# A change to a kernel

A Trainium2 kernel in raw Bass. Each change is traced through the code before it is run; then its result is given, and at the end why.

## The inputs

From the reference program:

~~~python
kernel_name = 'mk_seq_preln_d2_jaxref_r4_e1b466'
~~~

The reference program's inputs, by name, type and shape:

~~~text
L0_attn_x: float32 [1, 2048, 512]
L0_attn_W_xproj: float32 [96, 512]
L0_attn_W_dt: float32 [512, 64]
L0_attn_b_dt: float32 [512]
L0_attn_A_log: float32 [512, 16]
L0_attn_D_param: float32 [512]
L0_ffn_SU_ug: float32 [512]
L0_ffn_SU_dp: float32 [2048]
L0_ffn_Wscale_ug: float32 [4096]
L0_ffn_Wscale_dp: float32 [512]
L0_ffn_W_up: float32 [2048, 512]
L0_ffn_W_gate: float32 [2048, 512]
L0_ffn_W_down: float32 [512, 2048]
L1_attn_W_in: float32 [2048, 512]
L1_attn_conv_w: float32 [1024, 1024]
L1_attn_W_x: float32 [160, 1024]
L1_attn_W_dt: float32 [1024, 128]
L1_attn_b_dt: float32 [1024]
L1_attn_D: float32 [1024]
L1_attn_W_out: float32 [512, 1024]
L1_ffn_gate_w: float32 [64, 512]
L1_ffn_wg: float32 [64, 512, 192]
L1_ffn_wu: float32 [64, 512, 192]
L1_ffn_wd: float32 [64, 192, 512]
~~~

## The kernel

This version passes the check below. Parts that the changes do not touch are left out, as marked.

~~~python
import numpy as np
T, D = 2048, 512
P = 128
CH = 512
NCH = T // CH
TT = CH // P
KT = D // P
NS = 16
R = 64
F0 = 2048
M0 = F0 // P
HALF = M0 // 2
I1 = 1024
M1 = I1 // P
E, TOPK, CAP, FE = 64, 8, 128, 192
FH = FE // 2
# ... lines 17 to 19 left out
EPS = 1e-5
# ... lines 21 to 27 stand in the diff
    odd = np.zeros((n, n), np.int64)
# ... lines 29 to 32 left out
def build(nc, a):
# ... lines 34 to 40 left out
    sem = lambda n: top.enter_context(nc.semaphore(n))
    def wait(eng, s, v):
        if not (isinstance(v, int) and v <= 0):
            eng.wait_ge(s, v)
    def sb(ctx, name, shape, dt=fp32):
        return ctx.enter_context(nc.sbuf_tensor(name, shape, dt))
# ... lines 47 to 67 left out
    with top:
        S_const = sem("constants_ready")
# ... lines 70 to 73 left out
        bank = [top.enter_context(nc.psum_tensor(f"bank{i}", [P, 512], fp32)) for i in range(8)]
# ... lines 75 to 83 left out
        A = ExitStack()
        with A:
            n1, n2, n3, n4 = (Norm(n, A) for n in ("n1", "n2", "n3", "n4"))
# ... lines 87 to 94 left out
            su_dp, wsg, wsu = (vec[:, o + i * M0:o + (i + 1) * M0] for i in range(3))
            an = sb(A, "an", [P, KT, NS])
# ... lines 97 to 104 stand in the diff
            minus_one = sb(A, "minus_one", [P, 1])
            with ExitStack() as prep_only:
# ... lines 107 to 109 left out
                raw_d = sb(prep_only, "raw_d", [P, 2, M0 * P])
                wsdp = sb(prep_only, "wsdp", [P, D])
# ... lines 112 to 118 stand in the diff
            act8 = sb(A, "act8", [P, 2, HALF, CH], f32r)
# ... lines 120 to 126 stand in the diff
            spr = sb(A, "spr", [P, KT, CH])
            spc = sb(A, "spc", [P, 2, CH])
            with ExitStack() as scan_only:
                bx = sb(scan_only, "bx", [P, KT, CH])
                hc = sb(scan_only, "hc", [P, KT, CH])
            gate = sb(A, "gate", [P, KT, E])
            before_f = sb(A, "before_f", [P, P])
            before = sb(A, "before", [P, P], bf16)
# ... lines 135 to 145 left out
            PB, PC, dA, PF = bank[0], bank[1], bank[2:4], bank[4:8]
            HB = bank[0:4]
# ... lines 148 to 155 left out
            S_ring = [sem(f"ring_in{i}") for i in range(RING)]; S_dk = sem("down_block_used")
            S_an = sem("decay_rates"); S_cs = sem("scales_ready"); S_st0 = sem("state_zeroed")
            S_xd = sem("xdbl_mm"); S_hi = sem("xdbl_hi"); S_h2 = sem("xdbl_split"); S_dt = sem("dt_mm")
            S_abs = sem("sp_abs"); S_exp = sem("sp_exp"); S_ln = sem("sp_ln"); S_rel = sem("sp_relu")
            S_sp = sem("sp_corrected"); S_ro = sem("sp_one_added"); S_rs = sem("sp_rounded"); S_co = sem("sp_rest"); S_dl = sem("delta_ready"); S_u = sem("u_ready"); S_yi = sem("y_init")
            S_bb = sem("b_bcast"); S_cb = sem("c_bcast"); S_dA = sem("dA_ready"); S_bm = sem("bx_made")
# ... lines 162 to 168 stand in the diff
            S_sct = [sem("rows_out0"), sem("rows_out1")]
            RS = 17
            HEAD = 5
# ... lines 172 to 195 stand in the diff
            prep_at = {place: (i // 4, i % 4) for i, place in enumerate(prep_places)}
            fold_at = {state_at(0, 12 + m, 1): (0, m) for m in range(KT)} | {state_at(1, 1 + m, 1): (1, m) for m in range(KT)}
            FOLDS, PLAINS = 2 * KT, 2 * M1
            plain_at = {state_at(1, 5, 1) + 3 * i // 2: i for i in range(PLAINS)}
            borrowed_b, borrowed_c = {}, {}
            for c in range(NCH):
                for t in range(TT):
# ... lines 203 to 210 left out
                    if c + 1 < NCH:
                        bank_of[c, 5 + t // 2] = ("scan_T", c + 1, t)
# ... lines 213 to 221 stand in the diff
                    return S_x1, TT * c + i + 1
                if what == "ffn_T":
                    return n2.lo, TT * c + i + 1
                if what == "mixer_T":
                    return n3.lo, TT * c + i + 1
                if what == "scan_T":
                    return n1.xT, TT * c + i + 1
# ... lines 229 to 254 stand in the diff
                    gate_up = a["w_all"].rearrange("(t w) p (k s c) -> w t p k s c", w=3, k=KT, s=2)
                    down_ffn = a["w_all"][0:3 * M0].rearrange("(x m w) p (s g c) -> w m s g p x c", x=4, m=4, w=3, s=2, g=4)[2]
# ... lines 257 to 308 left out
                        r = 3 * tile_of(h, j) + ("gate", "up", "down").index(kind)
# ... lines 310 to 341 left out
                                load_conv(1)
# ... lines 343 to 357 stand in the diff
                        if pos == state_at(1, 4, 0):
# ... lines 359 to 393 left out
                def _(pe):
                    def transposes(n, i, t, b, src):
                        pe.wait_ge(n.xn, i + 1)
                        for k in range(KT):
                            last = nc.tensor.transpose(b[:, k * P:(k + 1) * P], src[:, k * P:(k + 1) * P], ident[:, :])
                        last.then_inc(n.tp, 1)
                    def ring_ready(q):
                        i = number_of_quantum[q]
# ... lines 402 to 413 stand in the diff
                                    pe.wait_ge(n2.lo, TT * (c + 1))
                                if j == 0 and kind_of_half == "mixer":
                                    pe.wait_ge(n3.lo, TT * (c + 1))
                                if j >= 2:
                                    pe.wait_ge(S_hg, i - 1)
                                elif h:
                                    pe.wait_ge(S_de, TT * h - 2 + 2 * j)
# ... lines 421 to 427 stand in the diff
                                last = nc.tensor.matmul(b[:, :], w[:, k, 1, :], x[:, 0, k, :], start=False, stop=(k == KT - 1))
                            last.then_inc(S_g if kind == "gate" else S_up, 1)
                            return
                        w = w.rearrange("p (s h) -> p s h", s=2)
# ... lines 432 to 445 stand in the diff
                        if kinds[i] == "u":
# ... lines 447 to 449 left out
                        wait(pe, S_pl, 4 * (i - 1) + m + 1)
                        for k in range(4):
                            x = raw_u[:, g % 2, k, :] if kinds[i] == "u" else \
                                rawd.rearrange("p (x m h) -> p x m h", x=4, m=4)[:, :, k, :]
                            last = nc.tensor.matmul(PF[m][:, :], had[:, 0 if H4[m][k] > 0 else 1, :], x,
# ... lines 455 to 488 left out
                    def y_transposes(c, t, b):
                        pe.wait_ge(S_ya, NS * (c + 1))
                        for k in range(KT):
                            last = nc.tensor.transpose(b[:, k * P:(k + 1) * P], y[c % 2][:, k, t * P:(t + 1) * P], ident[:, :])
                        last.then_inc(S_yT, 1)
                    def xdbl(c, b):
                        pe.wait_ge(n1.xT, TT * c + TT)
                        for k in range(KT):
                            last = nc.tensor.matmul(b[:, :], wxp[:, k, :], y[c % 2][:, k, :], start=(k == 0), stop=(k == KT - 1))
# ... lines 498 to 501 left out
                    def borrowed(c, n):
                        for b, lent in ((PC, borrowed_c), (PB, borrowed_b)):
                            if (c, n) not in lent:
                                continue
                            what, of, i = lent[c, n]
                            if b is PC:
                                wait(pe, S_cm, NS * c + n)
                            else:
                                pe.wait_ge(S_bm, NS * c + n + 1)
# ... lines 511 to 528 stand in the diff
                        for k in range(KT):
                            dt(0, k, HB[(k + 1) % 4])
# ... lines 531 to 534 left out
                    def states(c):
                        for n in range(NS):
# ... lines 537 to 548 left out
                            side(state_at(c, n, 3))
                    def mixer_T(c, t):
# ... lines 551 to 561 stand in the diff
                    def logits(i):
                        pe.wait_ge(n4.xT, i + 1)
                        if i:
                            pe.wait_ge(S_ex, i)
                            pe.wait_ge(S_r, RS * (i - 1) + 2)
                        else:
                            pe.wait_ge(S_sm, 16 * 4)
                        for k in range(KT):
                            last = nc.tensor.matmul(HB[2][:, 0:E], x4T[:, k, :], gate[:, k, :], start=(k == 0), stop=(k == KT - 1))
# ... lines 571 to 580 left out
                    for pos in range(DRAIN, LAST):
                        if pos == DRAIN + 4:
                            pe.wait_ge(n3.lo, TT * 3)
                            for t in range(TT):
# ... lines 585 to 591 stand in the diff
                        for i, base in enumerate(route_at):
# ... lines 593 to 599 left out
                                route_T(i)
                        side(pos)
# ... lines 602 to 615 stand in the diff
                        act.wait_ge(S_pmm, 4 * i + m + 1)
                        if kinds[i] == "u":
                            wait(act, S_su[m], 32 * g)
                            nc.scalar.activation(staged_u[:, 0, m, :], PF[m][:, :], ACT.Copy, scale=su_ug[:, m:m + 1]).then_inc(S_ph, 1)
                        else:
                            wait(act, S_sd[m % 2], 32 * (2 * g + m // 2))
                            nc.scalar.activation(staged_d[:, m % 2, 0, :], PF[m][:, :], ACT.Copy).then_inc(S_ph, 1)
# ... lines 623 to 628 left out
                    def side(pos):
# ... lines 630 to 637 left out
                        for h, kind, j in quanta_at.get(pos - 2, ()):
                            if kind == "up":
                                gated_hi(h, j)
# ... lines 641 to 646 stand in the diff
                                             ACT.Copy).then_inc(n.xT, 1)
                    def split_x(c, b):
                        act.wait_ge(S_xd, c + 1)
                        nc.scalar.activation(dtr, b[0:R, :], ACT.Copy)
                        nc.scalar.activation(xdr[c % 2][:, :], b[:, :], ACT.Copy).then_inc(S_hi, 1)
# ... lines 652 to 667 left out
                    def y_init(c):
                        act.wait_ge(S_u, c + 1)
                        for k in range(KT):
                            last = nc.scalar.activation(y[c % 2][:, k, :], y[c % 2][:, k, :], ACT.Copy, scale=dpar[:, k:k + 1])
                        last.then_inc(S_yi, 1)
                    def decay(c, n, k):
                        i = KT * (NS * c + n) + k
                        act.wait_ge(S_dl, c + 1)
                        wait(act, S_sc, i - 1)
                        nc.scalar.activation(dA[k % 2][:, :], dl[c % 2][:, k, :], ACT.Exp, scale=an[:, k, n:n + 1]).then_inc(S_dA, 1)
                    def borrowed(c, n):
                        for b, lent in ((PC, borrowed_c), (PB, borrowed_b)):
                            if (c, n) not in lent:
# ... lines 681 to 689 stand in the diff
                                split_x(of, b)
                            elif what == "dt":
                                softplus_exp(of, i, b)
                    def normed(n, c, t, dst):
                        act.wait_ge(n.nb, c + 1)
                        nc.scalar.activation(dst, xall[:, c, t, :], ACT.Identity, bias=n.nbt[:, t:t + 1],
                                             scale=n.rst[:, t:t + 1]).then_inc(n.xn, 1)
                    def norms(c, n, m):
                        if c >= 1:
# ... lines 699 to 717 stand in the diff
                        side(1)
                        split_x(0, HB[0])
# ... lines 720 to 768 left out
                    act.wait_ge(S_const, 1)
# ... lines 770 to 772 left out
                    for pos in range(DRAIN, LAST):
                        side(pos)
# ... lines 775 to 790 stand in the diff
                        for i, base in enumerate(route_at):
# ... lines 792 to 794 left out
                def _(dve):
                    def stats(n, t, src):
                        nc.vector.bn_stats(n.st6[:, t, :], src[:, t, :]).then_inc(n.bn, 1)
                    def aggregate(n, c):
                        dve.wait_ge(S_const, 1)
                        dve.wait_ge(n.bn, TT * (c + 1))
                        for t in range(TT):
                            last = nc.vector.bn_aggr(n.mvt[:, t, :], n.st6[:, t, :])
                        last.then_inc(n.mv, 1)
                        dve.wait_ge(n.mv, c + 1)
                        nc.vector.tensor_scalar(n.ngt[:, :], n.mvt[:, :, 0], -1.0, None, ALU.mult).then_inc(n.ng, 1)
                    def split_lo(n, i, t, b, dst):
                        dve.wait_ge(n.xT, i + 1)
# ... lines 808 to 823 stand in the diff
                            dve.wait_ge(S_dm, TT * h + t + 1)
                            if prior is None:
                                dve.wait_ge(S_x1, TT * (c + 1))
                            else:
                                dve.wait_ge(S_de, TT * prior + t + 1)
                            nc.vector.tensor_tensor(xall[:, c, t, :], xall[:, c, t, :], PF[t][:, :], ALU.add).then_inc(S_de, 1)
# ... lines 830 to 841 left out
                    def fold_lo(half, m):
                        i = KT * half + m
                        dve.wait_ge(S_mh, i + 1)
                        wait(dve, S_ms[i % 2], 32 * (i // 2))
                        nc.vector.tensor_tensor(fst[:, i % 2, 1, :], PF[m][:, :], fst[:, i % 2, 0, :].bitcast(fp32),
                                                ALU.subtract).then_inc(S_fl, 1)
                    def side(pos):
                        if pos - 1 in prep_at:
                            prep_lo(*prep_at[pos - 1])
# ... lines 851 to 859 stand in the diff
                        nc.vector.tensor_tensor(xdr[c % 2][96:P, :], b[96:P, :], xdr[c % 2][96:P, :].bitcast(fp32), ALU.subtract).then_inc(S_h2, 1)
                    def first_softplus():
                        for k in range(KT):
                            dve.wait_ge(S_exp, k + 1)
                            dve.wait_ge(S_rel, k + 1)
                            wait(dve, S_sp, k - 1)
# ... lines 866 to 882 left out
                    def borrowed(c, n):
                        for b, lent in ((PC, borrowed_c), (PB, borrowed_b)):
                            if (c, n) not in lent:
                                continue
                            what, of, i = lent[c, n]
# ... lines 888 to 896 stand in the diff
                        dve.wait_ge(S_de, TT * (half_of["ffn", m, 1] + 1))
# ... lines 898 to 900 left out
                    def scan_stats(c):
                        dve.wait_ge(S_x[c], 16)
                        for t in range(TT):
                            stats(n1, t, xall[:, c])
                        aggregate(n1, c)
# ... lines 906 to 912 stand in the diff
# ... lines 913 to 1030 left out
                    for pos in range(DRAIN, LAST):
                        side(pos)
                        if pos == DRAIN + 11:
                            dve.wait_ge(S_sm, 16 * 4)
                            nc.vector.memset(ones[:, :], 1.0)
# ... lines 1036 to 1045 stand in the diff
                                x1_added(c, t, HB[t])
# ... lines 1047 to 1053 stand in the diff
                        for i, base in enumerate(route_at):
                            if pos == base + 3:
# ... lines 1056 to 1062 stand in the diff
                            if pos == base + 1:
                                route(i, 0)
                @block.gpsimd
                def _(pool):
                    def add(c, n):
                        i = NS * c + n
                        pool.wait_ge(S_cm, i + 1)
                        wait(pool, S_ya, i)
# ... lines 1071 to 1079 stand in the diff
                    def side(pos):
# ... lines 1081 to 1086 stand in the diff
                            pool.wait_ge(S_rawd, 16 * (g + 1))
                            v = rawd.rearrange("p (m h) -> p m h", m=M0)
                            nc.gpsimd.tensor_tensor(v, v, wsdp[:, g * P:(g + 1) * P].unsqueeze(1).to_broadcast([P, M0, P]), ALU.mult).then_inc(S_wsc, 1)
# ... lines 1090 to 1111 left out
                    def softplus_sum(c):
                        pool.wait_ge(S_ln, c + 1)
                        pool.wait_ge(S_sp, KT * (c + 1))
                        nc.gpsimd.tensor_tensor(dl[c % 2][:, :, :], dl[c % 2][:, :, :], spr[:, :, :], ALU.add).then_inc(S_dl, 1)
                    def states(c):
                        for n in range(NS):
                            for m in range(4):
                                side(state_at(c, n, m))
                                if state_at(c, n, m) - 1 in plain_at:
# ... lines 1121 to 1127 stand in the diff
                                        norm_rstd(pool, n1, c + 1)
# ... lines 1129 to 1149 left out
                    for pos in range(DRAIN, LAST):
# ... lines 1151 to 1157 stand in the diff
                                for k in (2 * (pos - base - 6), 2 * (pos - base - 6) + 1):
                                    rows_out(i, k)
                            if pos == base:
                                t = i % TT
                                pool.wait_ge(S_const, 1)
# ... lines 1163 to 1168 left out
        C = ExitStack()
        with C:
# ... lines 1171 to 1179 left out
            tok = sb(C, "tok", [P, SLOTS], u32)
            CX, CG, CHT, CO = bank[0:2], bank[2:4], bank[4:6], bank[6:8]
# ... lines 1182 to 1272 left out
                    def tanh(q, i):
                        e = SLOTS * q + i
                        act.wait_ge(S_gm, e + 1)
                        wait(act, S_h, e - 1)
                        nc.scalar.activation(te[:, i % 2, :], CG[i % 2][:, 0:FE], ACT.Tanh, scale=0.5).then_inc(S_et, 1)
# ... lines 1278 to 1295 left out
                    def gated(q, i):
                        e = SLOTS * q + i
                        dve.wait_ge(S_xe[i], 16 * (q + 1))
                        wait(dve, S_ys, e - SLOTS + 1)
                        if not (isinstance(q, int) and q == 0):
                            dve.wait_ge(S_add[i % 2], 16 * (2 * q + i // 2 - 1))
                        nc.vector.tensor_scalar(wsc[:, i:i + 1], xe[:, i, ds(D + e, 1)], 0.5, None, ALU.mult)
                        nc.vector.tensor_copy(tok[:, i:i + 1], xe[:, i, ROW - 1:ROW]).then_inc(S_ws, 1)
                        dve.wait_ge(S_et, e + 1)
                        nc.vector.scalar_tensor_tensor(out=te[:, i % 2, :], in0=te[:, i % 2, :], scalar=1.0, in1=CG[i % 2][:, 0:FE],
                                                       op0=ALU.add, op1=ALU.mult).then_inc(S_eg, 1)
                        wait(dve, S_ht, e - 1)
                        dve.wait_ge(S_eg, e + 1)
                        nc.vector.tensor_tensor(he[:, i % 2, :], te[:, i % 2, :], CG[i % 2][:, FE:2 * FE], ALU.mult).then_inc(S_h, 1)
# ... lines 1310 to 1374 left out
~~~

## The check

Each version is built for the chip and then run in the instruction-level simulator with its race detector on. The run must end, and the outputs must be finite and agree with the reference within bounds. A version can fail by a data race, a semaphore race, a deadlock, NaN or inf, wrong values, a read of memory that it has not written, or a refusal by the build. The simulator fills memory that was never written with NaN and refuses most reads of bytes that still belong to an earlier tile. The race detector takes semaphore waits and drains, with what follows from them, as order. Queue order serves between TensorE's matmuls and transposes, except in the row-tile case below; on another engine it does not order a compute instruction's write after an earlier compute instruction's read, whatever the distance. It also counts as data races, when nothing orders them, two engines on one PSUM bank and 32-partition quadrant, reads included; two matmuls from different row tiles of one tiling mode into one bank and quadrant; and two Pool instructions in which different Q7 cores both read or both write the same 16 partitions, the cores being counted from each operand's start partition. A wait on an engine's compute instruction covers its earlier compute instructions. Most reads of SBUF or PSUM bytes last written under another tensor's name are refused, padding included.

## Change 1, to the kernel above

~~~diff
--- before.py
+++ after.py
@@ -21,7 +21,9 @@
 M2 = M0 + M1
 RING = 6
 SLOTS = 4
-HALVES = [(kind, c, part) for c in range(NCH) for kind, part in (("ffn", 0), ("ffn", 1), ("mixer", 0))]
+FFN = [[("ffn", c, part, HALF * part, HALF) for part in range(2)] for c in range(NCH)]
+MIX = [[("mixer", c, part, 4 * part, 4) for part in range(2)] for c in range(NCH - 1)] + [[("mixer", NCH - 1, 0, 0, M1)]]
+HALVES = FFN[0] + [h for c in range(2, NCH + 1) for h in MIX[c - 2][:1] + FFN[c - 1] + MIX[c - 2][1:]] + MIX[NCH - 1]
 def hadamard(n):
     i = np.arange(n)
     v = i[:, None] & i[None, :]
@@ -97,8 +99,8 @@
             gsh = sb(A, "gsh", [P, M2])
             cs = sb(A, "cs", [P, M2])
             state = sb(A, "state", [P, KT, NS])
-            xnt = sb(A, "xnt", [P, 2, D])
-            dtr = xnt[0:R, 0, :]
+            dtr = sb(A, "dtr", [R, CH])[:, :]
+            ups = sb(A, "ups", [P, 2, CH])
             xdr = [sb(A, f"xdr{i}", [P, CH], f32r) for i in range(2)]
             th = sb(A, "th", [P, 2, CH])
             one = sb(A, "one", [P, 1])
@@ -112,7 +114,7 @@
                 had = sb(prep_only, "had", [P, 2, P])
             rawd, sums = raw_d[:, 0, :], raw_d[:, 1, :]
             ring = sb(A, "ring", [P, RING, 2 * D], f32r)
-            xn2T = sb(A, "xn2T", [P, 2, KT, CH], f32r)
+            tokT = [sb(A, "tokT0", [P, 2, KT, CH], f32r)]
             with ExitStack() as fold_only:
                 winx = sb(fold_only, "winx", [P, M1, 512])
                 conv = sb(fold_only, "conv", [P, M1, 512])
@@ -120,7 +122,7 @@
             with ExitStack() as split_only:
                 fst = sb(split_only, "fst", [P, 2, 2, 512], f32r)
                 praw = sb(split_only, "praw", [P, 2, 512])
-            xT = sb(A, "xT", [P, 2, KT, CH], f32r)
+            tokT.append(sb(A, "tokT1", [P, 2, KT, CH], f32r))
             y = [sb(A, f"y{i}", [P, KT, CH]) for i in range(2)]
             dl = [sb(A, f"dl{i}", [P, KT, CH]) for i in range(2)]
             u = sb(A, "u", [P, KT, CH])
@@ -162,7 +164,7 @@
             S_sc = sem("scanned"); S_sv = sem("state_saved"); S_cm = sem("h_weighted"); S_ya = sem("y_added")
             S_yT = sem("y_transposed"); S_x1 = sem("x1_made")
             S_g = sem("gate_mm"); S_up = sem("up_mm"); S_th = sem("tanh_done"); S_hg = sem("half_gated")
-            S_gt = sem("gated"); S_ah = sem("gated_hi"); S_al = sem("gated_lo")
+            S_gt = sem("gated"); S_uc = sem("up_scaled"); S_ah = sem("gated_hi"); S_al = sem("gated_lo")
             S_dm = sem("down_mm"); S_de = sem("down_added"); S_x3 = sem("x3_stored")
             S_fill = sem("slots_filled"); S_sm = sem("routing_constants"); S_bt = sem("triangle_ready")
             S_lg = sem("logits_mm"); S_r = sem("route_step"); S_ex = sem("route_exp"); S_pm = sem("place_mm")
@@ -172,24 +174,29 @@
             SPAN = 4 * NS
             state_at = lambda c, n, m: HEAD + SPAN * c + 4 * n + m
             DRAIN = HEAD + SPAN * NCH
-            half_of = {h: i for i, h in enumerate(HALVES)}
+            half_of = {h[:3]: i for i, h in enumerate(HALVES)}
+            pairs_of = [h[4] for h in HALVES]
+            first_pair = [sum(pairs_of[:h]) for h in range(len(HALVES))]
             quanta = [(h, kind, j) for h in range(len(HALVES))
-                      for kind, j in [(w, j) for j in range(HALF) for w in ("gate", "up")] + [("down", j) for j in range(HALF)]]
-            PER = 3 * HALF
+                      for kind, j in [(w, j) for j in range(pairs_of[h]) for w in ("gate", "up")] + [("down", j) for j in range(pairs_of[h])]]
             number_of_quantum = {q: i for i, q in enumerate(quanta)}
             quanta_at = {}
-            def spread(items, places):
+            def spread(halves, places):
+                items = [q for h in halves for q in quanta if q[0] == half_of[h]]
+                n = len(places)
                 for i, place in enumerate(places):
-                    n = len(places)
                     quanta_at.setdefault(place, []).extend(items[i * len(items) // n:(i + 1) * len(items) // n])
             for c in range(1, NCH):
-                first = PER * half_of["ffn", c - 1, 0]
                 if c >= 2:
-                    spread(quanta[first - PER:first], range(state_at(c, 0, 2), state_at(c, 5, 0)))
-                spread(quanta[first:first + 2 * PER], range(state_at(c, 5, 0), state_at(c, 14, 1)))
-            spread(quanta[-4 * PER:-PER], range(DRAIN + 2, DRAIN + 2 + 3 * PER))
-            spread(quanta[-PER:], range(DRAIN + 6 + 3 * PER, DRAIN + 6 + 4 * PER))
-            END = DRAIN + 6 + 4 * PER
+                    spread([("mixer", c - 2, 0)], range(state_at(c, 0, 3), state_at(c, 5, 0)))
+                spread([("ffn", c - 1, 0), ("ffn", c - 1, 1)], range(state_at(c, 5, 0), state_at(c, 13, 2)))
+                if c >= 2:
+                    spread([("mixer", c - 2, 1)], range(state_at(c, 13, 2), state_at(c + 1, 0, 1)))
+            START = DRAIN + 2
+            TURN = START + 5 * 12
+            END = TURN + 3 * 12
+            spread([("mixer", 2, 0), ("ffn", 3, 0), ("ffn", 3, 1)], range(START, TURN))
+            spread([("mixer", 2, 1), ("mixer", 3, 0)], range(TURN, END))
             kinds = [w for w in "uduuuduuduud"]
             group_of = [kinds[:i].count(kinds[i]) for i in range(len(kinds))]
             prep_places = list(range(3, 3 + 4 * len(kinds)))
@@ -213,9 +220,9 @@
                         bank_of[c, 9 + t // 2] = ("dt", c + 1, t)
                 if c + 1 < NCH:
                     borrowed_c[c, 7] = ("xdbl", c + 1, 0)
-            mixer_T_in_drain = {(2, 2): DRAIN, (2, 3): DRAIN + 1, (3, 0): DRAIN + 4 + 3 * PER, (3, 1): DRAIN + 4 + 3 * PER,
-                                (3, 2): DRAIN + 5 + 3 * PER, (3, 3): DRAIN + 5 + 3 * PER}
-            route_at = [DRAIN + 12 + 5 * i for i in range(12)] + [END + 1 + 3 * i for i in range(4)]
+            mixer_T_in_drain = {(2, 2): DRAIN, (2, 3): DRAIN + 1, (3, 0): TURN + 8, (3, 1): TURN + 9, (3, 2): TURN + 10, (3, 3): TURN + 11}
+            EARLY = 2 * TT
+            route_at = [DRAIN + 12 + 5 * i for i in range(EARLY)] + [TURN + 14 + 5 * i for i in range(TT)] + [END + 1 + 3 * i for i in range(TT)]
             LAST = route_at[-1] + 10
             def returned(what, c, i):
                 if what == "yT":
@@ -229,26 +236,24 @@
                 if what == "xdbl":
                     return S_h2, c + 1
                 return S_rel, KT * c + i + 1
+            x3_half = [half_of["mixer", c, 1 if c + 1 < NCH else 0] for c in range(NCH)]
             def used(q):
                 h, kind, j = quanta[q]
                 if kind == "gate":
-                    return S_g, HALF * h + j + 1
+                    return S_g, first_pair[h] + j + 1
                 if kind == "up":
-                    return S_up, HALF * h + j + 1
-                if j < HALF - 1:
-                    return S_dk, (HALF - 1) * h + j + 1
+                    return S_up, first_pair[h] + j + 1
+                if j < pairs_of[h] - 1:
+                    return S_dk, first_pair[h] - h + j + 1
                 return S_dm, TT * (h + 1)
             def tile_of(h, j):
-                kind, _, part = HALVES[h]
-                return HALF * part + j if kind == "ffn" else M0 + j
-            def operand(h):
-                kind, c, _ = HALVES[h]
-                return xn2T if kind == "ffn" or c == NCH - 1 else xT
+                kind, _, part, first, _ = HALVES[h]
+                return first + j if kind == "ffn" else M0 + first + j
             def before_half(h):
-                kind, c, part = HALVES[h]
+                kind, c, part = HALVES[h][:3]
                 if kind == "ffn" and part == 0:
                     return None
-                return half_of["ffn", c, 0 if kind == "ffn" else 1]
+                return half_of[kind, c, part - 1] if part else half_of["ffn", c, 1]
             with nc.Block() as block:
                 @block.sync
                 def _(sp):
@@ -343,15 +348,15 @@
                     def refill(pos):
                         for q in quanta_at.get(pos, ()):
                             i = number_of_quantum[q] + RING
-                            if i == PER * half_of["mixer", 0, 0]:
+                            if i < len(quanta) and quanta[i] == (half_of["mixer", 0, 0], "gate", 0):
                                 for s in S_ms:
                                     sp.wait_ge(s, 16 * (FOLDS + PLAINS))
                             if i < len(quanta):
                                 load_ring(i)
                     def x3_out(pos):
                         for h, kind, j in quanta_at.get(pos - 2, ()):
-                            if HALVES[h][0] == "mixer" and (kind, j) == ("down", HALF - 1):
-                                c = HALVES[h][1]
+                            of, c, part = HALVES[h][:3]
+                            if of == "mixer" and (of, c, part + 1) not in half_of and (kind, j) == ("down", pairs_of[h] - 1):
                                 sp.wait_ge(S_de, TT * (h + 1))
                                 sp.dma_start(chunk(acc[0], c), xall[:, c]).then_inc(S_x3, 16)
                     def plain(pos):
@@ -402,12 +407,12 @@
                         pe.wait_ge(S_ring[i % RING], 16 * (i // RING + 1))
                         return ring[:, i % RING, :]
                     def quantum(h, kind, j):
-                        kind_of_half, c, part = HALVES[h]
-                        i = HALF * h + j
+                        kind_of_half, c, _, _, pairs = HALVES[h]
+                        i = first_pair[h] + j
                         w = ring_ready((h, kind, j))
                         if kind != "down":
                             w = w.rearrange("p (k s c) -> p k s c", k=KT, s=2)
-                            x = operand(h)
+                            x = tokT[c % 2]
                             b = PF[2 * (j % 2) + (0 if kind == "gate" else 1)]
                             if kind == "gate":
                                 if j == 0 and kind_of_half == "ffn":
@@ -421,7 +426,7 @@
                                 else:
                                     pe.wait_ge(S_fl, FOLDS)
                             elif j >= 2:
-                                pe.wait_ge(S_gt, i - 1)
+                                pe.wait_ge(S_uc, i - 1)
                             for k in range(KT):
                                 nc.tensor.matmul(b[:, :], w[:, k, 0, :], x[:, 0, k, :], start=(k == 0), stop=False)
                                 nc.tensor.matmul(b[:, :], w[:, k, 0, :], x[:, 1, k, :], start=False, stop=False)
@@ -432,14 +437,15 @@
                         pe.wait_ge(S_al, i + 1)
                         for t in range(TT):
                             if j == 0 and t % 2 == 0:
-                                pe.wait_ge(S_gt, HALF * h + HALF - 1 + t // 2)
+                                pe.wait_ge(S_hg, first_pair[h] + pairs - 1 + t // 2)
+                                pe.wait_ge(S_uc, first_pair[h] + pairs - 1 + t // 2)
                             tok = slice(t * P, (t + 1) * P)
                             nc.tensor.matmul(PF[t][:, :], act8[:, 0, j, tok], w[:, 0, :], start=(j == 0), stop=False)
                             nc.tensor.matmul(PF[t][:, :], act8[:, 0, j, tok], w[:, 1, :], start=False, stop=False)
-                            last = nc.tensor.matmul(PF[t][:, :], act8[:, 1, j, tok], w[:, 0, :], start=False, stop=(j == HALF - 1))
-                            if j == HALF - 1:
+                            last = nc.tensor.matmul(PF[t][:, :], act8[:, 1, j, tok], w[:, 0, :], start=False, stop=(j == pairs - 1))
+                            if j == pairs - 1:
                                 last.then_inc(S_dm, 1)
-                        if j < HALF - 1:
+                        if j < pairs - 1:
                             last.then_inc(S_dk, 1)
                     def prep(i, m):
                         g = group_of[i]
@@ -511,18 +517,18 @@
                             if what == "yT":
                                 y_transposes(of, i, b)
                             elif what == "ffn_T":
-                                transposes(n2, TT * of + i, i, b, xnt[:, i % 2, :])
+                                transposes(n2, TT * of + i, i, b, spr[:, i, :])
                             elif what == "mixer_T":
                                 transposes(n3, TT * of + i, i, b, spr[:, i, :])
                             elif what == "scan_T":
-                                transposes(n1, TT * of + i, i, b, xnt[:, i % 2, :])
+                                transposes(n1, TT * of + i, i, b, spr[:, i, :])
                             elif what == "xdbl":
                                 xdbl(of, b)
                             else:
                                 dt(of, i, b)
                     def first_head():
                         for t in range(TT):
-                            transposes(n1, t, t, HB[t], xnt[:, t % 2, :])
+                            transposes(n1, t, t, HB[t], spr[:, t, :])
                         side(1)
                         xdbl(0, HB[0])
                         side(2)
@@ -551,11 +557,13 @@
                         if c == 2:
                             pe.wait_ge(S_cm, NS * NCH)
                         else:
-                            pe.wait_ge(S_r, RS * 3 * TT)
+                            pe.wait_ge(S_r, RS * EARLY)
                         transposes(n3, TT * c + t, t, HB[t], spr[:, t, :])
                     def route_T(i):
                         if i == 0:
                             pe.wait_ge(n2.lo, TT * NCH)
+                        elif i == EARLY:
+                            pe.wait_ge(n3.lo, TT * NCH)
                         else:
                             pe.wait_ge(n4.xT, i)
                         transposes(n4, i, i % TT, HB[0], row[:, i % 2, 0:D])
@@ -585,7 +593,7 @@
                                 y_transposes(NCH - 1, t, HB[t])
                         if pos in (DRAIN + 7, DRAIN + 9):
                             for t in range(pos - DRAIN - 7, pos - DRAIN - 5):
-                                transposes(n2, TT * (NCH - 1) + t, t, HB[t], xnt[:, t % 2, :])
+                                transposes(n2, TT * (NCH - 1) + t, t, HB[t], spr[:, t, :])
                         for c, t in mixer_T_in_drain:
                             if mixer_T_in_drain[c, t] == pos:
                                 mixer_T(c, t)
@@ -602,14 +610,18 @@
                 @block.scalar
                 def _(act):
                     def tanh(h, j):
-                        i = HALF * h + j
+                        i, m = first_pair[h] + j, tile_of(h, j)
                         act.wait_ge(S_g, i + 1)
                         wait(act, S_al, i - 1)
-                        m = tile_of(h, j)
                         nc.scalar.activation(th[:, i % 2, :], PF[2 * (j % 2)][:, :], ACT.Tanh, scale=gsh[:, m:m + 1]).then_inc(S_th, 1)
+                    def up_out(h, j):
+                        i, m = first_pair[h] + j, tile_of(h, j)
+                        act.wait_ge(S_up, i + 1)
+                        wait(act, S_gt, i - 1)
+                        nc.scalar.activation(ups[:, i % 2, :], PF[2 * (j % 2) + 1][:, :], ACT.Copy, scale=cs[:, m:m + 1]).then_inc(S_uc, 1)
                     def gated_hi(h, j):
-                        i = HALF * h + j
-                        act.wait_ge(S_gt, i + 1)
+                        act.wait_ge(S_gt, first_pair[h] + j + 1)
+                        i = first_pair[h] + j
                         nc.scalar.activation(act8[:, 0, j, :], th[:, i % 2, :], ACT.Copy).then_inc(S_ah, 1)
                     def prep_hi(i, m):
                         g = group_of[i]
@@ -641,6 +653,8 @@
                         for h, kind, j in quanta_at.get(pos - 1, ()):
                             if kind == "gate":
                                 tanh(h, j)
+                            elif kind == "up":
+                                up_out(h, j)
                     def evac(n, i, t, b, dst):
                         act.wait_ge(n.tp, i + 1)
                         nc.scalar.activation(dst[:, :, t * P:(t + 1) * P], b[:, :].rearrange("p (k q) -> p k q", k=KT),
@@ -681,9 +695,9 @@
                                 continue
                             what, of, i = lent[c, n]
                             if what == "ffn_T":
-                                evac(n2, TT * of + i, i, b, xn2T[:, 0])
+                                evac(n2, TT * of + i, i, b, tokT[of % 2][:, 0])
                             elif what == "mixer_T":
-                                evac(n3, TT * of + i, i, b, xT[:, 0])
+                                evac(n3, TT * of + i, i, b, tokT[of % 2][:, 0])
                             elif what == "scan_T":
                                 evac(n1, TT * of + i, i, b, y[of % 2])
                             elif what == "xdbl":
@@ -699,19 +713,19 @@
                             if (n, m) in ((2, 3), (3, 2)):
                                 for t in ((0, 1) if n == 2 else (2, 3)):
                                     wait(act, n2.tp, TT * (c - 1) + t - 1 if n == 3 else 0)
-                                    normed(n2, c - 1, t, xnt[:, t % 2, :])
-                            if (n, m) == (14, 3):
+                                    normed(n2, c - 1, t, spr[:, t, :])
+                            if (n, m) == (14, 1):
                                 for t in range(TT):
                                     normed(n3, c - 1, t, spr[:, t, :])
                         if c + 1 < NCH and (n, m) in ((4, 3), (5, 2)):
                             for t in ((0, 1) if n == 4 else (2, 3)):
                                 wait(act, n2.tp, TT * c)
                                 wait(act, n1.tp, TT * (c + 1) + t - 1 if n == 5 else 0)
-                                normed(n1, c + 1, t, xnt[:, t % 2, :])
+                                normed(n1, c + 1, t, spr[:, t, :])
                     def first_head():
                         for t in range(TT):
                             wait(act, n1.tp, t - 1)
-                            normed(n1, 0, t, xnt[:, t % 2, :])
+                            normed(n1, 0, t, spr[:, t, :])
                             if t >= 1:
                                 evac(n1, t - 1, t - 1, HB[t - 1], y[0])
                         evac(n1, TT - 1, TT - 1, HB[TT - 1], y[0])
@@ -775,16 +789,16 @@
                         if pos in (DRAIN + 6, DRAIN + 8):
                             for t in range(pos - DRAIN - 6, pos - DRAIN - 4):
                                 wait(act, n2.tp, TT * (NCH - 1) + t - 1 if t >= 2 else 0)
-                                normed(n2, NCH - 1, t, xnt[:, t % 2, :])
-                        if pos == mixer_T_in_drain[3, 0] - 1:
+                                normed(n2, NCH - 1, t, spr[:, t, :])
+                        if pos == TURN + 6:
                             for t in range(TT):
                                 normed(n3, NCH - 1, t, spr[:, t, :])
                         if pos in (DRAIN + 7, DRAIN + 9):
                             for t in range(pos - DRAIN - 7, pos - DRAIN - 5):
-                                evac(n2, TT * (NCH - 1) + t, t, HB[t], xn2T[:, 0])
+                                evac(n2, TT * (NCH - 1) + t, t, HB[t], tokT[1][:, 0])
                         for c, t in mixer_T_in_drain:
                             if mixer_T_in_drain[c, t] == pos:
-                                evac(n3, TT * c + t, t, HB[t], operand(half_of["mixer", c, 0])[:, 0])
+                                evac(n3, TT * c + t, t, HB[t], tokT[c % 2][:, 0])
                         for i, base in enumerate(route_at):
                             if pos == base + 3:
                                 route_exp(i)
@@ -808,16 +822,11 @@
                         tok = slice(t * P, (t + 1) * P)
                         nc.vector.tensor_tensor(dst[:, 1, :, tok], b[:, :].rearrange("p (k q) -> p k q", k=KT),
                                                 dst[:, 0, :, tok].bitcast(fp32), ALU.subtract).then_inc(n.lo, 1)
-                    def gated(h, j):
-                        i, m = HALF * h + j, tile_of(h, j)
-                        g, up = PF[2 * (j % 2)], PF[2 * (j % 2) + 1]
+                    def half_gated(h, j):
+                        i = first_pair[h] + j
                         dve.wait_ge(S_th, i + 1)
-                        nc.vector.scalar_tensor_tensor(out=th[:, i % 2, :], in0=th[:, i % 2, :], scalar=1.0, in1=g[:, :],
+                        nc.vector.scalar_tensor_tensor(out=th[:, i % 2, :], in0=th[:, i % 2, :], scalar=1.0, in1=PF[2 * (j % 2)][:, :],
                                                        op0=ALU.add, op1=ALU.mult).then_inc(S_hg, 1)
-                        dve.wait_ge(S_up, i + 1)
-                        dve.wait_ge(S_hg, i + 1)
-                        nc.vector.scalar_tensor_tensor(out=th[:, i % 2, :], in0=up[:, :], scalar=cs[:, m:m + 1],
-                                                       in1=th[:, i % 2, :], op0=ALU.mult, op1=ALU.mult).then_inc(S_gt, 1)
                     def down_added(h):
                         c, prior = HALVES[h][1], before_half(h)
                         for t in range(TT):
@@ -851,9 +860,9 @@
                         if pos - 1 in fold_at:
                             fold_lo(*fold_at[pos - 1])
                         for h, kind, j in quanta_at.get(pos - 1, ()):
-                            if kind == "up":
-                                gated(h, j)
-                            elif (kind, j) == ("down", HALF - 1):
+                            if kind == "gate":
+                                half_gated(h, j)
+                            elif (kind, j) == ("down", pairs_of[h] - 1):
                                 down_added(h)
                     def split_x_lo(c, b):
                         dve.wait_ge(S_hi, c + 1)
@@ -888,9 +897,9 @@
                             if what == "yT":
                                 x1_added(of, i, b)
                             elif what == "ffn_T":
-                                split_lo(n2, TT * of + i, i, b, xn2T)
+                                split_lo(n2, TT * of + i, i, b, tokT[of % 2])
                             elif what == "mixer_T":
-                                split_lo(n3, TT * of + i, i, b, xT)
+                                split_lo(n3, TT * of + i, i, b, tokT[of % 2])
                             elif what == "xdbl":
                                 split_x_lo(of, b)
                     def mixer_stats(m):
@@ -906,7 +915,7 @@
                     def norms(c, n, m):
                         if c >= 1 and (n, m) == (2, 1):
                             aggregate(n2, c - 1)
-                        if c >= 1 and (n, m) == (14, 1):
+                        if c >= 1 and (n, m) == (13, 3):
                             mixer_stats(c - 1)
                         if c + 1 < NCH and (n, m) == (3, 3):
                             scan_stats(c + 1)
@@ -1036,10 +1045,10 @@
                             nc.vector.memset(chosen_sum[:, :], 0.0)
                             nc.vector.tensor_copy(before[:, :], before_f[:, :]).then_inc(S_bt, 1)
                         for c, t in mixer_T_in_drain:
-                            if c == 3 and mixer_T_in_drain[c, t] == pos + 2 and t == 0:
+                            if (c, t) == (3, 0) and pos == TURN + 2:
                                 mixer_stats(c)
                             if mixer_T_in_drain[c, t] == pos:
-                                split_lo(n3, TT * c + t, t, HB[t], operand(half_of["mixer", c, 0]))
+                                split_lo(n3, TT * c + t, t, HB[t], tokT[c % 2])
                         c = NCH - 1
                         if pos == DRAIN + 4:
                             for t in range(TT):
@@ -1047,7 +1056,7 @@
                             aggregate(n2, c)
                         if pos in (DRAIN + 7, DRAIN + 9):
                             for t in range(pos - DRAIN - 7, pos - DRAIN - 5):
-                                split_lo(n2, TT * c + t, t, HB[t], xn2T)
+                                split_lo(n2, TT * c + t, t, HB[t], tokT[1])
                         for i, base in enumerate(route_at):
                             if pos == base + 5:
                                 route(i, 2)
@@ -1056,7 +1065,7 @@
                                 route(i, 1)
                         for i, base in enumerate(route_at):
                             if pos == base:
-                                dve.wait_ge(S_de, TT * half_of["mixer", i // TT, 0] + i % TT + 1)
+                                dve.wait_ge(S_de, TT * x3_half[i // TT] + i % TT + 1)
                                 stats(n4, i % TT, xall[:, i // TT])
                                 dve.wait_ge(n4.bn, i + 1)
                                 nc.vector.bn_aggr(n4.mvt[:, i % TT, :], n4.st6[:, i % TT, :]).then_inc(n4.mv, 1)
@@ -1071,9 +1080,14 @@
                         if n == 0:
                             pool.wait_ge(S_yi, c + 1)
                         nc.gpsimd.tensor_tensor(y[c % 2][:, :, :], y[c % 2][:, :, :], hc[:, :, :], ALU.add).then_inc(S_ya, 1)
+                    def gated(h, j):
+                        i = first_pair[h] + j
+                        pool.wait_ge(S_uc, i + 1)
+                        pool.wait_ge(S_hg, i + 1)
+                        nc.gpsimd.tensor_tensor(th[:, i % 2, :], th[:, i % 2, :], ups[:, i % 2, :], ALU.mult).then_inc(S_gt, 1)
                     def gated_lo(h, j):
-                        i = HALF * h + j
-                        pool.wait_ge(S_const, 1)
+                        i = first_pair[h] + j
+                        pool.wait_ge(S_gt, i + 1)
                         pool.wait_ge(S_ah, i + 1)
                         nc.gpsimd.tensor_tensor(act8[:, 1, j, :], th[:, i % 2, :], act8[:, 0, j, :].bitcast(fp32),
                                                 ALU.subtract).then_inc(S_al, 1)
@@ -1081,6 +1095,9 @@
                         for h, kind, j in quanta_at.get(pos - 2, ()):
                             if kind == "up":
                                 gated_lo(h, j)
+                        for h, kind, j in quanta_at.get(pos - 1, ()):
+                            if kind == "up":
+                                gated(h, j)
                     def butterfly(g, part):
                         p, q = (rawd, sums) if part == 1 else (sums, rawd)
                         if part == 0:
@@ -1121,7 +1138,7 @@
                                     plain_lo(plain_at[state_at(c, n, m) - 1])
                                 if c >= 1 and (n, m) == (2, 2):
                                     norm_rstd(pool, n2, c - 1)
-                                if c >= 1 and (n, m) == (14, 2):
+                                if c >= 1 and (n, m) == (14, 0):
                                     norm_rstd(pool, n3, c - 1)
                                 if c + 1 < NCH:
                                     if (n, m) == (4, 1):
@@ -1151,7 +1168,7 @@
                         side(pos)
                         if pos == DRAIN + 5:
                             norm_rstd(pool, n2, NCH - 1)
-                        if pos == mixer_T_in_drain[3, 0] - 2:
+                        if pos == TURN + 4:
                             norm_rstd(pool, n3, 3)
                         for i, base in enumerate(route_at):
                             if base + 6 <= pos < base + 10:
~~~

### Trace

1. Hunks in order.
- `HALVES`: five-field entries; mixers of chunks 0 to 2 split into two halves of 4 pairs.
- `xnt` removed; `dtr` gets its own tile; new `ups` [P,2,CH].
- `xn2T`, `xT` become `tokT[0]`, `tokT[1]`, chosen by `c % 2`.
- New semaphore `S_uc`.
- `first_pair`, `pairs_of`, new `spread` ranges, `START`, `TURN`, `END`.
- `mixer_T_in_drain`, `route_at`, `EARLY` = 8.
- `used`, `tile_of`, `before_half`, `x3_half`, `refill`, `x3_out` re-indexed.
- PE `quantum`: waits on `S_uc` and `S_hg` replace `S_gt`.
- n1 and n2 norms and transposes move from `xnt` to `spr[:, t, :]`.
- `mixer_T`, `route_T` waits.
- ACT `up_out` writes `ups` from PF; DVE keeps `half_gated`; Pool gains `gated`.
- n3 statistics move to (13,3), (14,0), (14,1), and in the drain to `TURN` + 2, 4, 6.

2. Order and counts. `HALVES`: 0 ffn0.0, 1 ffn0.1, 2 mix0.0, 3 ffn1.0, 4 ffn1.1, 5 mix0.1, 6 mix1.0, 7 ffn2.0, 8 ffn2.1, 9 mix1.1, 10 mix2.0, 11 ffn3.0, 12 ffn3.1, 13 mix2.1, 14 mix3.0. The spread order matches: c=1 gives 0,1; c=2 gives 2,3,4,5; c=3 gives 6,7,8,9; the drain gives 10 to 14. The drain has 12+48 = 60 quanta on 60 places and 12+24 = 36 on 36. `first_pair` = 0,8,16,20,28,36,40,44,52,60,64,68,76,84,88, all even, so `i % 2` equals `j % 2`. `S_dk` rises pairs−1 per half, so `first_pair[h] - h + j + 1` is right. `tile_of` for mixer part 1 gives 16+4+j. `before_half(5)` is 2, and `before_half(2)` is 1. Half 9 runs to `state_at(4,0,1)` = 262, so its last place is 261 = `DRAIN`, which `side` covers in the drain loop. The indices agree.

3. Does the gated chain order `th`, `ups` and PF? `up_out(i)` waits `S_gt >= i - 1`, the end of Pool's `gated(i-2)`, the last reader of `ups[:, i % 2]`. `gated(i)` waits `S_uc` and `S_hg` at i+1. `tanh(i)` waits `S_al >= i - 1`; `gated_lo(i-2)` followed `S_ah`, so both readers of `th` are done. The gate bank is read by `tanh`, then by `half_gated` behind `S_th`; PE rewrites it behind `S_hg >= i - 1`. The up bank has ACT as its only reader, and PE waits `S_uc >= i - 1`. For j = 0, 1 the gate waits `S_de`, or `S_fl` in half 0. Down at j=0, t=0 writes PF[0], PF[1] after `first_pair + pairs - 1`, which is pair pairs−2 (even); t=2 covers the odd pair. Pool's `gated` has SBUF operands only, all from partition 0. This chain is closed.

4. Deadlock in dense places? Halves 3, 4 put 48 quanta on places 20 to 53 of the chunk, 34 places, so some hold two. On Pool `gated_lo` (pos−2) precedes `gated` (pos−1). On ACT `gated_hi` (pos−2) precedes `tanh` and `up_out` (pos−1). Gates two pairs apart are 4 quanta apart, hence at least 2 places: `tanh(i)` at p+1 needs `gated_lo(i-2)`, whose up quantum is 3 quanta back, at p−1 or earlier, issued by p+1 and needing only `gated_hi` earlier in ACT's queue. No cycle appears there.

5. Which `tokT` does each half read, and when is it rewritten? During scan chunk 2, `ffn_T` of chunk 1 writes `tokT[1]`, and `mixer_T` of chunk 1 overwrites it late. Half 5 (mix0.1) reads `tokT[0]` from place (13,2) to (0,0) of chunk 3. `ffn_T` of chunk 2 rewrites `tokT[0]` in chunk 3 after the norms at (2,3); `evac` waits `n.tp`, a later PE instruction, which covers the matmuls of half 5. `mixer_T` of chunk 1 follows `mixer_stats`, which waits `S_de` of ffn1.1. In the drain, (2,2) and (2,3) write `tokT[0]` while half 9 uses `tokT[1]`. `ffn_T` of chunk 3 at `DRAIN + 7` comes after half 9's last quantum on PE. Half 13 reads `tokT[0]`, and mix3 transposes go to `tokT[1]` at `TURN + 8` to 11, before half 14 at `TURN + 12`. Sound.

6. First reads after aliasing. `tokT0` lies over `prep_only`, `tokT1` over `split_only`. `tokT[0]` is first written in chunk 1 near n=3, as `xn2T` was. `tokT[1]` was first written by `mixer_T` of chunk 0; now `mixer_T` of chunk 0 goes to `tokT[0]`, and `tokT[1]` is first written in chunk 2, which is later. The 4 KiB `xnt` gives way to `dtr` 2 KiB and `ups` 4 KiB, +2 KiB per partition; the total cannot be formed from the printed lines.

7. `spr` gains new writers. Its other users include softplus (relu into `spr`), Pool's `softplus_sum` reading `spr[:, :, :]` then `S_dl`, and n3. For chunk c+1 the dt work is lent at n = 9, 10. `decay(c+1)` waits `S_dl >= c + 2` on ACT, so `normed(n2)` at (2,3) follows that read. It must also follow the n3 transposes of slots 0 to 3 from the previous chunk. Their places are left out; ACT's `evac(n3)` waits `n3.tp`. In the drain, (2,2) and (2,3) sit at `DRAIN`, `DRAIN + 1`, which shows that t = 2, 3 fall at the start of the next chunk, before (2,3). `normed(n1)` waits `n2.tp >= TT * c`. Relu after n1 transposes follows `evac(n1)` on ACT. These close.

8. The n3 norm moved earlier: `normed(n3, c-1)` at (14,1) instead of (14,3) overwrites all of `spr`. Is it ordered after Pool's `softplus_sum(c+1)`? Its only wait is `act.wait_ge(n.nb, c + 1)`, incremented by Pool's `norm_rstd(pool, n3, c - 1)`, moved from (14,2) to (14,0). A wait on a Pool compute instruction covers earlier Pool compute instructions, so the order holds exactly when `softplus_sum` is issued on Pool before (14,0). The printed context shows `if c + 1 < NCH:` continuing after (4,1); the line that places `softplus_sum` and the ACT and DVE softplus places are left out. If it sat at (14,0) or (14,1), the move would expose a race; the printed lines do not decide this.

9. Drain. `route_at` = `DRAIN` + 12 to 47, then `TURN` + 14, 19, 24, 29, then `END` + 1, 4, 7, 10. `mixer_T(3)` waits `S_r >= RS * 8`; route 7 ends at `DRAIN + 52`, before `TURN + 8` = `DRAIN + 70`. `route_T(8)` on HB[0] waits `n3.lo >= 16`, which follows the drained banks; earlier n4 evacuations lie behind `S_r`. Route 8 statistics wait `S_de` of half 13, whose last down is at `TURN + 11` and is added at +12. `mixer_stats(3)` at `TURN + 2` needs half 12, added at `TURN`. `normed(n3, 3)` follows the n2 evacuations at `DRAIN + 9`. Routes 0 to 7 need halves 5 and 9, added by `DRAIN + 1`. Half 14 is added at `END`, before `END + 1`. `x3_out` fires for halves 5, 9, 13, 14: four stores.

10. Weighing. No printed line yields a certain fault. The riskiest new accesses are `up_out`'s write of `ups`, closed by `wait(act, S_gt, i - 1)`, and the earlier n3 write into `spr`, closed by the `n.nb` wait provided `softplus_sum` precedes it on Pool. Space growth of 2 KiB is the other open risk. The forecast is a pass, with a race on `spr` as the next most likely outcome.

Verdict before the run: it passes the check (chance of passing: 57 in 100).

### Result

The version passed the check. It also gave the right result on a Trainium2 chip.

## Why change 1 passed

A near version was refused by the build:

~~~text
ValueError: I-11803: Engine Pool is invalid for TensorScalarPtr instruction. Must be DVE. A scalar_tensor_tensor runs only on the Vector engine (DVE), and the compiler refuses the program. Use nc.vector.scalar_tensor_tensor
  line 1166, in _: states(c)
  line 1136, in states: side(state_at(c, n, m))
  line 1100, in side: gated(h, j)
  line 1083, in gated: nc.gpsimd.scalar_tensor_tensor(out=a0, in0=th[:, i % 2, :], scalar=1.0, in1=a0,
~~~

From that version to this one (the hunks that bear on the fault; 11 others are left out):

~~~diff
--- before.py
+++ after.py
@@ -423,5 +421,5 @@
                                     pe.wait_ge(n3.lo, TT * (c + 1))
                                 if j >= 2:
-                                    pe.wait_ge(S_gc, i - 1)
+                                    pe.wait_ge(S_hg, i - 1)
                                 elif h:
                                     pe.wait_ge(S_de, TT * h - 2 + 2 * j)
@@ -611,19 +610,18 @@
                 @block.scalar
                 def _(act):
-                    def gate_out(h, j):
-                        i = first_pair[h] + j
+                    def tanh(h, j):
+                        i, m = first_pair[h] + j, tile_of(h, j)
                         act.wait_ge(S_g, i + 1)
-                        wait(act, S_hg, i - 1)
-                        m, g = tile_of(h, j), PF[2 * (j % 2)]
-                        nc.scalar.activation(th[:, i % 2, :], g[:, :], ACT.Tanh, scale=gsh[:, m:m + 1]).then_inc(S_th, 1)
-                        nc.scalar.activation(act8f[:, 0, j, :], g[:, :], ACT.Copy).then_inc(S_gc, 1)
+                        wait(act, S_al, i - 1)
+                        nc.scalar.activation(th[:, i % 2, :], PF[2 * (j % 2)][:, :], ACT.Tanh, scale=gsh[:, m:m + 1]).then_inc(S_th, 1)
                     def up_out(h, j):
                         i, m = first_pair[h] + j, tile_of(h, j)
                         act.wait_ge(S_up, i + 1)
-                        nc.scalar.activation(act8f[:, 1, j, :], PF[2 * (j % 2) + 1][:, :], ACT.Copy,
-                                             scale=cs[:, m:m + 1]).then_inc(S_uc, 1)
+                        wait(act, S_gt, i - 1)
+                        nc.scalar.activation(ups[:, i % 2, :], PF[2 * (j % 2) + 1][:, :], ACT.Copy, scale=cs[:, m:m + 1]).then_inc(S_uc, 1)
                     def gated_hi(h, j):
                         act.wait_ge(S_gt, first_pair[h] + j + 1)
-                        nc.scalar.activation(act8[:, 1, j, :], act8f[:, 0, j, :], ACT.Copy).then_inc(S_ah, 1)
+                        i = first_pair[h] + j
+                        nc.scalar.activation(act8[:, 0, j, :], th[:, i % 2, :], ACT.Copy).then_inc(S_ah, 1)
                     def prep_hi(i, m):
                         g = group_of[i]
@@ -825,4 +823,9 @@
                         nc.vector.tensor_tensor(dst[:, 1, :, tok], b[:, :].rearrange("p (k q) -> p k q", k=KT),
                                                 dst[:, 0, :, tok].bitcast(fp32), ALU.subtract).then_inc(n.lo, 1)
+                    def half_gated(h, j):
+                        i = first_pair[h] + j
+                        dve.wait_ge(S_th, i + 1)
+                        nc.vector.scalar_tensor_tensor(out=th[:, i % 2, :], in0=th[:, i % 2, :], scalar=1.0, in1=PF[2 * (j % 2)][:, :],
+                                                       op0=ALU.add, op1=ALU.mult).then_inc(S_hg, 1)
                     def down_added(h):
                         c, prior = HALVES[h][1], before_half(h)
@@ -858,5 +861,7 @@
                             fold_lo(*fold_at[pos - 1])
                         for h, kind, j in quanta_at.get(pos - 1, ()):
-                            if (kind, j) == ("down", pairs_of[h] - 1):
+                            if kind == "gate":
+                                half_gated(h, j)
+                            elif (kind, j) == ("down", pairs_of[h] - 1):
                                 down_added(h)
                     def split_x_lo(c, b):
@@ -1078,17 +1083,12 @@
                     def gated(h, j):
                         i = first_pair[h] + j
-                        a0, a1 = act8f[:, 0, j, :], act8f[:, 1, j, :]
-                        pool.wait_ge(S_th, i + 1)
-                        pool.wait_ge(S_gc, i + 1)
-                        nc.gpsimd.scalar_tensor_tensor(out=a0, in0=th[:, i % 2, :], scalar=1.0, in1=a0,
-                                                       op0=ALU.add, op1=ALU.mult).then_inc(S_hg, 1)
                         pool.wait_ge(S_uc, i + 1)
                         pool.wait_ge(S_hg, i + 1)
-                        nc.gpsimd.tensor_tensor(a0, a0, a1, ALU.mult).then_inc(S_gt, 1)
+                        nc.gpsimd.tensor_tensor(th[:, i % 2, :], th[:, i % 2, :], ups[:, i % 2, :], ALU.mult).then_inc(S_gt, 1)
                     def gated_lo(h, j):
                         i = first_pair[h] + j
                         pool.wait_ge(S_gt, i + 1)
                         pool.wait_ge(S_ah, i + 1)
-                        nc.gpsimd.tensor_tensor(act8[:, 0, j, :], act8f[:, 0, j, :], act8f[:, 1, j, :],
+                        nc.gpsimd.tensor_tensor(act8[:, 1, j, :], th[:, i % 2, :], act8[:, 0, j, :].bitcast(fp32),
                                                 ALU.subtract).then_inc(S_al, 1)
                     def side(pos):
~~~

The riskiest place is the gated product, now spread over three engines. Pool cannot touch PSUM, as the Trainium skill's page "PSUM — Partial Sum Buffer" states, so part of the work must stay elsewhere.

This version keeps the fused step on DVE: `half_gated` runs `nc.vector.scalar_tensor_tensor` with the gate bank as `in1`. ScalarE's `up_out` copies the up bank into `ups` with scale `cs`. Pool gets only a `tensor_tensor` multiply of `th` and `ups`, both in SBUF.

The near version copied the gate bank to `act8f` and ran `nc.gpsimd.scalar_tensor_tensor` in `gated`. The build refused it at I-11803: "Engine Pool is invalid for TensorScalarPtr instruction. Must be DVE." That rule comes from the message. The original kernel had the same instruction on `nc.vector`. The rest of the near version is not run.

The waits close the new chain. `up_out` waits `wait(act, S_gt, i - 1)` before it reuses a slot of `ups`. `gated` waits `S_uc` and `S_hg`. `gated_lo` waits `S_gt` and `S_ah`. `tanh` waits `wait(act, S_al, i - 1)` before it rewrites `th`. PE refills the gate bank behind `pe.wait_ge(S_hg, i - 1)`, which follows both readers because `half_gated` waits `S_th`.

The trace in hindsight. Step 3 decided it by closing `th`, `ups` and the PF banks. It tested Pool's operands, not whether Pool accepts the instruction, which is where the near version failed.

Step 4 is false in "needing only `gated_hi`": `gated_lo` has two waits, `S_gt` and `S_ah`, and `gated` behind `S_gt` needs `S_uc` and `S_hg`. These are issued a place earlier, so no cycle follows.

Step 6 (`tokT0` over `prep_only`), step 7 (softplus and n3 transpose places) and step 8 (`softplus_sum` place) rested on left-out lines. The pass settles that the added 2 KiB fits and that the detector found the writes into `spr` ordered.

To carry over. When an elementwise step moves from DVE to Pool, check both the operand memory (no PSUM) and the instruction itself: the build accepts this `tensor_tensor` multiply on Pool but refuses `scalar_tensor_tensor`. For each new staging buffer, find the wait that lets a slot be rewritten.
